# GpSimd constant set-up: ordering of the last fills of the step and bias-selector tiles

A Trainium2 kernel in raw Bass, reviewed for correctness before it was run.

## The reference

~~~python
import numpy as np
import jax
import jax.numpy as jnp
def _softmax(x, axis=-1):
    return jax.nn.softmax(x, axis=axis)
def _gelu(x):
    return jax.nn.gelu(x, approximate=True)
def _silu(x):
    return jax.nn.silu(x)
def _sigmoid(x):
    return jax.nn.sigmoid(x)
def _layernorm(x, axis=-1, eps=1e-05):
    m = jnp.mean(x, axis=axis, keepdims=True)
    v = jnp.var(x, axis=axis, keepdims=True)
    return (x - m) / jnp.sqrt(v + eps)
def _scatter_add(tgt, idx, src, axis=0):
    return tgt.at[idx].add(src)
def _segment_sum(src, seg, n):
    return jax.ops.segment_sum(src, seg, n)
kernel_name = 'mk_macaron_d1_jaxref_r8_c54fbb'
def setup_inputs(seed: int=0):
    np.random.seed(seed)
    _w = jnp.asarray
    def _L0_attn_setup():
        import jax, jax.numpy as jnp
        import numpy as np
        key = jax.random.key(seed)
        ks = jax.random.split(key, 5)
        B, T, D = (4, 512, 128)
        x = jax.random.normal(ks[0], (B, T, D), dtype=jnp.float32)
        Wqkv = jax.random.normal(ks[1], (D, 3 * D), dtype=jnp.float32) * D ** (-0.5)
        bqkv = jax.random.normal(ks[2], (3 * D,), dtype=jnp.float32) * 0.02
        Wout = jax.random.normal(ks[3], (D, D), dtype=jnp.float32) * D ** (-0.5)
        bout = jax.random.normal(ks[4], (D,), dtype=jnp.float32) * 0.02
        return {'x': x, 'Wqkv': Wqkv, 'bqkv': bqkv, 'Wout': Wout, 'bout': bout}
    _L0_attn_in = _L0_attn_setup()
    def _L0_ffn_setup():
        import jax, jax.numpy as jnp
        import numpy as np
        N_EMBD = 128
        NUM_EXPERTS = 8
        TOP_K = 2
        D_FF = 4 * N_EMBD
        B, S = (4, 256)
        key = jax.random.key(seed)
        ks = jax.random.split(key, 7)
        scale = lambda fan_in: 1.0 / np.sqrt(fan_in)
        x = jax.random.normal(ks[0], (B, S, N_EMBD), dtype=jnp.float32)
        W_router = jax.random.normal(ks[1], (N_EMBD, NUM_EXPERTS), dtype=jnp.float32) * scale(N_EMBD)
        b_router = jnp.zeros((NUM_EXPERTS,), dtype=jnp.float32)
        W1 = jax.random.normal(ks[2], (NUM_EXPERTS, N_EMBD, D_FF), dtype=jnp.float32) * scale(N_EMBD)
        b1 = jnp.zeros((NUM_EXPERTS, D_FF), dtype=jnp.float32)
        W2 = jax.random.normal(ks[3], (NUM_EXPERTS, D_FF, N_EMBD), dtype=jnp.float32) * scale(D_FF)
        b2 = jnpp = jnp.zeros((NUM_EXPERTS, N_EMBD), dtype=jnp.float32)
        return {'x': x, 'W_router': W_router, 'b_router': b_router, 'W1': W1, 'b1': b1, 'W2': W2, 'b2': b2}
    _L0_ffn_in = _L0_ffn_setup()
    _d = {'L0_attn_x': _L0_attn_in['x'], 'L0_attn_Wqkv': _L0_attn_in['Wqkv'], 'L0_attn_bqkv': _L0_attn_in['bqkv'], 'L0_attn_Wout': _L0_attn_in['Wout'], 'L0_attn_bout': _L0_attn_in['bout'], 'L0_ffn_W_router': _L0_ffn_in['W_router'], 'L0_ffn_b_router': _L0_ffn_in['b_router'], 'L0_ffn_W1': _L0_ffn_in['W1'], 'L0_ffn_b1': _L0_ffn_in['b1'], 'L0_ffn_W2': _L0_ffn_in['W2'], 'L0_ffn_b2': _L0_ffn_in['b2']}
    _x0 = _d['L0_attn_x']
    _d['L0_attn_x'] = jax.random.normal(jax.random.fold_in(jax.random.key(seed), 1), (4, 512, 128), dtype=_x0.dtype)
    del _x0
    return _d
def reference(L0_attn_x, L0_attn_Wqkv, L0_attn_bqkv, L0_attn_Wout, L0_attn_bout, L0_ffn_W_router, L0_ffn_b_router, L0_ffn_W1, L0_ffn_b1, L0_ffn_W2, L0_ffn_b2):
    def _L0_attn_ref(x, Wqkv, bqkv, Wout, bout):
        import jax, jax.numpy as jnp
        import numpy as np
        qkv = jnp.einsum('btd,de->bte', x, Wqkv) + bqkv
        q, k, v = jnp.split(qkv, 3, axis=-1)
        q = q / jnp.linalg.norm(q, axis=-1, keepdims=True)
        k = k / jnp.linalg.norm(k, axis=-1, keepdims=True)
        kv = jnp.sum(k * v, axis=-2, keepdims=True)
        out = q * kv
        return jnp.einsum('btd,de->bte', out, Wout) + bout
    def _L0_ffn_ref(x, W_router, b_router, W1, b1, W2, b2):
        import jax, jax.numpy as jnp
        import numpy as np
        N_EMBD = 128
        NUM_EXPERTS = 8
        TOP_K = 2
        D_FF = 4 * N_EMBD
        B, S = (4, 256)
        Bv, Sv, D = x.shape
        flat_x = x.reshape(-1, D)
        T = flat_x.shape[0]
        logits = flat_x @ W_router + b_router
        top_vals, top_idx = jax.lax.top_k(logits, TOP_K)
        neg_inf = jnp.full_like(logits, -jnp.inf)
        sparse_logits = neg_inf.at[jnp.arange(T)[:, None], top_idx].set(top_vals)
        router_weights = jax.nn.softmax(sparse_logits, axis=-1)
        final_output = jnp.zeros_like(flat_x)
        for e in range(NUM_EXPERTS):
            expert_mask = jnp.any(top_idx == e, axis=-1)
            h = jax.nn.relu(flat_x @ W1[e] + b1[e])
            y = h @ W2[e] + b2[e]
            w = router_weights[:, e] * expert_mask.astype(x.dtype)
            final_output = final_output + y * w[:, None]
        return final_output.reshape(Bv, Sv, D)
    x = L0_attn_x
    x = x + 0.5 * _L0_ffn_ref(_layernorm(x, axis=-1), L0_ffn_W_router, L0_ffn_b_router, L0_ffn_W1, L0_ffn_b1, L0_ffn_W2, L0_ffn_b2)
    x = x + _L0_attn_ref(_layernorm(x, axis=-1), L0_attn_Wqkv, L0_attn_bqkv, L0_attn_Wout, L0_attn_bout)
    x = x + 0.5 * _L0_ffn_ref(_layernorm(x, axis=-1), L0_ffn_W_router, L0_ffn_b_router, L0_ffn_W1, L0_ffn_b1, L0_ffn_W2, L0_ffn_b2)
    return x
_drawn_inputs = setup_inputs
def setup_inputs(seed=0):
    import zlib
    import numpy as np
    out = dict(_drawn_inputs(seed))
    spreads = {'L0_ffn_b_router': (0.0, 0.1), 'L0_ffn_b1': (0.0, 0.1), 'L0_ffn_b2': (0.0, 0.1)}
    factors = {'L0_attn_bqkv': 2.812}
    for name, (base, spread) in spreads.items():
        noise = np.random.default_rng([zlib.crc32(name.encode()), seed]).standard_normal(out[name].shape)
        drawn = base * np.exp(spread * noise) if base else spread * noise
        out[name] = jnp.asarray(drawn.astype(out[name].dtype))
    for name, factor in factors.items():
        out[name] = (out[name] * factor).astype(out[name].dtype)
    return out
~~~

## The kernel before

This version failed with a data race:

~~~text
RaceCondition: Serialization hazard (Pool instruction with Q7 core 2 writing SBUF partitions 32-47 then Pool instruction with Q7 core 0 writing SBUF partitions 32-47): the earlier instruction is Pool instruction #20 and engine Pool is only synchronized with Pool instructions through #19 when the current instruction issues; two Q7 cores both reading, or both writing, the same 16 SBUF partitions at the same time can corrupt data and hang the Pool engine (seen on trn2 hardware). Make the Pool engine wait for the earlier instruction's completion before it issues the current one.
Earlier instruction:
I-265 :  PL Memset wait:S[consts]>=14 out=[dt.float32@steps_set:[[8, 128], [1, 1]]] mode=Const constant=3212836864  update:S[consts]++1
Current instruction:
I-267 :  PL Memset out=[dt.float16@pick2_set+4096:[[128, 1], [1, 128]]] mode=Const constant=21504  update:S[consts]++1
~~~

Parts that the change does not touch are left out, as marked.

~~~python
from contextlib import ExitStack
import concourse.bass as bass
from concourse import mybir
P = 128
F32 = mybir.dt.float32
F16 = mybir.dt.float16
I32 = mybir.dt.int32
ALU = mybir.AluOpType
ACT = mybir.ActivationFunctionType
AX_X = mybir.AxisListType.X
EPS = 1e-5
W1_SCALE = 16.0
W2_SCALE = 64.0
FAR = -3.0e38
OFFSET = 0.5
UNITS = [(0, (0,)), (0, (1, 2)), (0, (3,)), (1, (0,)), (1, (1,)), (1, (2,)), (1, (3,))]
def macaron(nc, x, w_qkv, b_qkv, w_out, b_out, w_router, b_router, w1, b1, w2, b2, out):
    BATCH, SEQ, D = x.shape
    E, _, FF = w1.shape
    CH = FF // P
    TB = SEQ // P
    NT = BATCH * TB
    LAYERS = 2
    GROUP = TB * D
    AHEAD = 2
    assert D == P
    U = len(UNITS)
    tiles = [E + (2 * SEQ * len(bs) - E) // P for _, bs in UNITS]
    first = [sum(tiles[:u]) for u in range(U + 1)]
    MAXT = max(tiles)
    KMAX = max(len(bs) for _, bs in UNITS) * TB
    unit_of = {(l, b): u for u, (l, bs) in enumerate(UNITS) for b in bs}
    units_in = [sum(l == k for l, _ in UNITS) for k in range(LAYERS)]
    ROUTE_LEN, PICK_LEN, ATT_LEN = 11, 7, 27
# ... lines 35 to 40 left out
    GAP = 18
# ... lines 42 to 62 left out
    TICKS = max(final.values()) + 8
# ... lines 64 to 69 left out
    x_rows = [nc.dram_tensor(f"x_rows{u}", (tiles[u] * P, 2 * D), F16, kind="Internal").ap() for u in range(U)]
    y_rows = [nc.dram_tensor(f"y_rows{u}", (tiles[u] * P, D), F32, kind="Internal").ap() for u in range(U)]
    with ExitStack() as ctx:
        def sb(name, shape, dt=F32):
            return ctx.enter_context(nc.sbuf_tensor(name, shape, dt))
        def sem(name):
            return ctx.enter_context(nc.semaphore(name))
        bank = [ctx.enter_context(nc.psum_tensor(f"bank{i}", [P, 512], F32)) for i in range(8)]
# ... lines 78 to 119 left out
        t0 = sb("t0", [P, NT, E])
        t1 = sb("t1", [P, NT, E])
        t2 = sb("t2", [P, E, E])
        t3 = sb("t3", [P, MAXT, E - 1])
        t4 = sb("t4", [P, E, KMAX])
        t5 = sb("t5", [P, 2, NT, E])
        top = sb("top", [P, 2, NT])
        pr = sb("pr", [P, NT])
        oh = sb("oh", [P, 2, NT, E])
        mask16 = sb("mask16", [P, NT, E], F16)
        til = sb("til", [P, E])
        start_t = sb("start_t", [P, E])
        base = sb("base", [P, NT, E])
        slot_f = sb("slot_f", [P, 2, NT])
        eid_f = sb("eid_f", [P, MAXT])
        slot_i = sb("slot_i", [P, LAYERS, 2, NT], I32)
        eid = sb("eid", [P, U, MAXT], I32)
        dlt = sb("dlt", [P, LAYERS, NT])
        ex = sb("ex", [P, LAYERS, NT])
        den = sb("den", [P, NT])
        wgt = sb("wgt", [P, LAYERS, 2, NT])
        xT = [sb(f"xT{i}", [P, 2, MAXT * P], F16) for i in range(3)]
        h_s = sb("h_s", [P, 3, 2, FF], F16)
        y_sb = [sb(f"y_sb{i}", [P, MAXT, D]) for i in range(2)]
        pairs = sb("pairs", [P, E * FF])
        assert E * FF >= 8 * GROUP
        b1_row = pairs[0:1, 0:E * FF]
        part, kxv, v_sb, res_b = (pairs[:, 2 * k * GROUP:2 * (k + 1) * GROUP].rearrange("p (b t d) -> p b t d", b=2, t=TB)
                                  for k in range(4))
        k_sq = sb("k_sq", [P, 2, D])
        wout_b = sb("wout_b", [P, 2, D])
        kv_sum = sb("kv_sum", [P, BATCH])
        a_mv = sb("a_mv", [P, NT, 2])
        a_stats = sb("a_stats", [P, NT, 6])
        a_sq = sb("a_sq", [P, 3, NT])
        a_root = sb("a_root", [P, 3, NT])
        a_rstd = sb("a_rstd", [P, 3, NT])
        a_level = sb("a_level", [P, NT])
        a_shift = sb("a_shift", [P, NT])
        assert E * FF >= 8 * GROUP and E * CH * D >= 2 * BATCH * GROUP
        w1_room = w1_raw[:, :, :].rearrange("p e f -> p (e f)")
        w2_room = w2_raw[:, :, :, :].rearrange("p e c d -> p (e c d)")
        a_xn = w1_room[:, 0:2 * GROUP].rearrange("p (b t d) -> p b t d", b=2, t=TB)
        a_xT = w1_room[:, 2 * GROUP:4 * GROUP].rearrange("p (b n) -> p b n", b=2)
        q32 = w1_room[:, 4 * GROUP:6 * GROUP].rearrange("p (b n) -> p b n", b=2)
        q_sq = w1_room[:, 6 * GROUP:8 * GROUP].rearrange("p (b n) -> p b n", b=2)
        back = w2_room[:, 0:2 * BATCH * GROUP].rearrange("p (b c t d) -> p b c t d", b=BATCH, c=2, t=TB)
        x_in = [sem(f"x_in{b}") for b in range(BATCH)]
        wr_in = sem("wr_in")
        b1_in = sem("b1_in")
        qkv_in = sem("qkv_in")
        wo_in = sem("wo_in")
        b2_in = sem("b2_in")
        w1_in = [sem(f"w1_in{e}") for e in range(E)]
        w2_in = [sem(f"w2_in{e}") for e in range(E)]
        consts = sem("consts")
        wr_ps = sem("wr_ps")
        wr_ok = sem("wr_ok")
        qkv_ps = sem("qkv_ps")
        qkv_ok = sem("qkv_ok")
        w1_ps = sem("w1_ps")
        w1_hi = sem("w1_hi")
        w1_lo = sem("w1_lo")
        w2_hi = sem("w2_hi")
        w2_lo = sem("w2_lo")
        b2_hi = sem("b2_hi")
        b2_ok = sem("b2_ok")
        r_var = sem("r_var")
        r_dev = sem("r_dev")
        r_s = sem("r_s")
        r_xn = sem("r_xn")
        r_hi = sem("r_hi")
        r_lo = sem("r_lo")
        r_T = sem("r_T")
        r_xT = sem("r_xT")
        r_lg = sem("r_lg")
        r_lgc = sem("r_lgc")
        r_mask = sem("r_mask")
        r_dlt = sem("r_dlt")
        r_pre = sem("r_pre")
        r_base = sem("r_base")
        r_slot = sem("r_slot")
        r_eid = sem("r_eid")
        r_ex = sem("r_ex")
        s_done = [sem(f"s_done{u}") for u in range(U)]
        CHUNK = 5
        x_ld = [[sem(f"x_ld{i}_{c}") for c in range((MAXT + CHUNK - 1) // CHUNK)] for i in range(3)]
        e_up = sem("e_up")
        e_hi = sem("e_hi")
        e_lo = sem("e_lo")
        e_down = sem("e_down")
        e_y = sem("e_y")
        y_st = [sem(f"y_st{u}") for u in range(U)]
        c_got = [sem(f"c_got{b}") for b in range(BATCH)]
        c_part = sem("c_part")
        c_done = sem("c_done")
        a_var = sem("a_var")
        a_dev = sem("a_dev")
        a_s = sem("a_s")
        a_rb = sem("a_rb")
        a_n = sem("a_n")
        a_T = sem("a_T")
        a_xTc = sem("a_xTc")
        a_kvm = sem("a_kvm")
        a_q = sem("a_q")
        a_v = sem("a_v")
        a_kxv = sem("a_kxv")
        a_kk = sem("a_kk")
        a_rk = sem("a_rk")
        a_qe = sem("a_qe")
        a_p = sem("a_p")
        a_sum = sem("a_sum")
        a_rq = sem("a_rq")
        a_w = sem("a_w")
        a_y = sem("a_y")
        a_res = sem("a_res")
        chain = sem("chain")
        out_st = sem("out_st")
        def order(l, b):
            return l * BATCH + b
        def cols(l, b):
            return slice(order(l, b) * TB, order(l, b) * TB + TB)
        def span(u):
            bs = UNITS[u][1]
            return slice(bs[0] * TB, (bs[-1] + 1) * TB)
        def chunks(u):
            return [(k, min(k + CHUNK, tiles[u])) for k in range(0, tiles[u], CHUNK)]
        def stores(u):
            return (tiles[u] + 1) // 2
        block = ctx.enter_context(nc.Block())
        @block.sync
        def _(sp):
            def row(ap):
                return ap.rearrange("(a n) -> a n", a=1)
            sp.dma_start(res[:, 0:TB, :], x_v[0]).then_inc(x_in[0], 16)
            sp.dma_start(wr[:, :], w_router).then_inc(wr_in, 16)
            sp.dma_start(br_row[:, :], row(b_router)).then_inc(wr_in, 16)
            sp.dma_start(b1_row[:, :], b1.rearrange("(a e) f -> a (e f)", a=1)).then_inc(b1_in, 16)
            for e in range(E):
                sp.dma_start(w1_raw[:, e, :], w1[e]).then_inc(w1_in[e], 16)
                sp.dma_start(w2_raw[:, e, :, :], w2[e].rearrange("(c p) d -> p c d", p=P)).then_inc(w2_in[e], 16)
                if e in (0, 1, 2):
                    b = e + 1
                    sp.dma_start(res[:, b * TB:(b + 1) * TB, :], x_v[b]).then_inc(x_in[b], 16)
                if e == 1:
                    for half in (0, 32):
                        sp.dma_start(b2_raw[half:half + 1, :], b2.rearrange("(a e) d -> a (e d)", a=1)).then_inc(b2_in, 16)
            sp.dma_start(wqkv[:, :], w_qkv).then_inc(qkv_in, 16)
            sp.dma_start(bqkv_row[:, :], row(b_qkv)).then_inc(qkv_in, 16)
            sp.dma_start(wout[:, :], w_out).then_inc(wo_in, 16)
            sp.dma_start(b_o[:, :], row(b_out).to_broadcast((P, D))).then_inc(wo_in, 16)
            def load_sorted(u):
                sp.wait_ge(s_done[u], 16 * 2 * TB * len(UNITS[u][1]))
                if u >= 3:
                    sp.wait_ge(e_up, first[u - 2])
                for c, (k, m) in enumerate(chunks(u)):
                    sp.dma_start_transpose(xT[u % 3][:, :, k * P:m * P], x_rows[u][k * P:m * P, :]).then_inc(x_ld[u % 3][c], 16)
            def store_rows(u, k, m):
                sp.wait_ge(e_y, first[u] + m)
                sp.dma_start(y_rows[u][k * P:m * P, :].rearrange("(j p) d -> p j d", p=P), y_sb[u % 2][:, k:m, :]).then_inc(y_st[u], 16)
            def store_out(b):
                sp.wait_ge(c_done, order(1, b) + 1)
                sp.dma_start(out_v[b], res[:, b * TB:(b + 1) * TB, :]).then_inc(out_st, 16)
            for n in range(TICKS):
                for u in due(n, begin, -2):
                    load_sorted(u)
                if n in down_at:
                    u, j = down_at[n]
                    if j % 2 or j == tiles[u] - 1:
                        store_rows(u, j - j % 2, j + 1)
                for b in due(n, final, 5):
                    store_out(b)
            sp.wait_ge(out_st, 16 * BATCH)
        @block.gpsimd
        def _(pool):
            g = nc.gpsimd
            g.memset(ident[:, :], 0.0).then_inc(consts, 1)
            g.memset(ones16[:, :], 1.0).then_inc(consts, 1)
            g.memset(ones[:, :], 1.0).then_inc(consts, 1)
            g.memset(ones_e[:, :, :], 1.0).then_inc(consts, 1)
            g.memset(lift[:, :], 1.0 / (D * OFFSET)).then_inc(consts, 1)
            g.memset(pick2[:, :], 0.0).then_inc(consts, 1)
            g.memset(b2_s[:, :, :], 0.0).then_inc(consts, 1)
            pool.wait_ge(consts, 7)
            g.affine_select(out=ident[:, :], in_=ident[:, :], compare_op=ALU.not_equal, fill=1.0, base=0,
                            pattern=[[-1, P]], channel_multiplier=1).then_inc(consts, 1)
            pool.wait_ge(consts, 8)
            g.tensor_scalar(centre[:, :], ident[:, :], -1.0 / D, None, ALU.add).then_inc(consts, 1)
            g.affine_select(out=before16[:, :], in_=ones16[:, :], compare_op=ALU.is_gt, fill=0.0, base=0,
                            pattern=[[1, P]], channel_multiplier=-1).then_inc(consts, 1)
            g.affine_select(out=before_e[:, :, :], in_=ones_e[:, :, :], compare_op=ALU.is_gt, fill=0.0, base=0,
                            pattern=[[1, E], [-1, E]], channel_multiplier=0).then_inc(consts, 1)
            g.iota(iota_tile[:, :], [[1, MAXT]], base=0, channel_multiplier=0,
                   allow_small_or_imprecise_dtypes=True).then_inc(consts, 1)
            g.iota(prio[:, :], [[-1, E]], base=E, channel_multiplier=0,
                   allow_small_or_imprecise_dtypes=True).then_inc(consts, 1)
            g.iota(steps[:, :], [[P, KMAX]], base=0, channel_multiplier=0,
                   allow_small_or_imprecise_dtypes=True).then_inc(consts, 1)
            pool.wait_ge(consts, 14)
            g.memset(steps[:, 0:1], -1.0).then_inc(consts, 1)
            g.memset(pick2[0:1, :], W1_SCALE * W2_SCALE / 16.0).then_inc(consts, 1)
            g.memset(pick2[32:33, :], W1_SCALE * W2_SCALE / 16.0).then_inc(consts, 1)
            def scatter(u):
                l, bs = UNITS[u]
                pool.wait_ge(r_lo, order(l, bs[-1]) + 1)
                pool.wait_ge(r_slot, u + 1)
                for t in range(bs[0] * TB, (bs[-1] + 1) * TB):
                    for c in range(2):
                        g.indirect_dma_start(x_rows[u], bass.IndirectOffsetOnAxis(ap=slot_i[:, l, c, t:t + 1], axis=0),
                                             x_s[:, t, :, :].rearrange("p h d -> p (h d)"), None,
                                             bounds_check=tiles[u] * P - 1, oob_is_err=False).then_inc(s_done[u], 16)
            def gather(u):
                l, bs = UNITS[u]
                pool.wait_ge(y_st[u], 16 * stores(u))
                for b in bs:
                    if l:
                        pool.wait_ge(c_done, order(0, b) + 1)
                    else:
                        pool.wait_ge(w2_lo, E)
                    for t in range(TB):
                        for c in range(2):
                            g.indirect_dma_start(back[:, b, c, t, :], None, y_rows[u],
                                                 bass.IndirectOffsetOnAxis(ap=slot_i[:, l, c, b * TB + t:b * TB + t + 1], axis=0)
                                                 ).then_inc(c_got[b], 16)
            for n in range(TICKS):
                for u in due(n, pick, PICK_LEN):
                    scatter(u)
                for u in range(U):
                    if n == begin[u] + 2 * tiles[u] + 5:
                        gather(u)
        @block.scalar
        def _(act):
            s = nc.scalar
            def weight_up_hi(e):
                act.wait_ge(w1_ps, e + 1)
                s.activation(w1_s[:, e, 0, :], (ps_b, ps_c)[e % 2][:, :], ACT.Copy, scale=W1_SCALE).then_inc(w1_hi, 1)
            def weight_down_hi(e):
                act.wait_ge(w2_in[e], 16)
                s.activation(w2_s[:, e, :, 0, :], w2_raw[:, e, :, :], ACT.Copy, scale=W2_SCALE).then_inc(w2_hi, 1)
            def fold_router():
                act.wait_ge(wr_ps, 1)
                s.activation(wr_c[:, :], ps_d[:, 0:E], ACT.Copy).then_inc(wr_ok, 1)
            def fold_qkv():
                act.wait_ge(qkv_ps, 1)
                s.activation(wqkv_c[:, :], ps_a[:, 0:3 * D], ACT.Copy).then_inc(qkv_ok, 1)
            def split_b2():
                act.wait_ge(b2_in, 32)
                act.wait_ge(consts, 17)
                s.activation(b2_s[0:1, :, :].rearrange("p e d -> p (e d)"), b2_raw[0:1, :], ACT.Copy, scale=16.0).then_inc(b2_hi, 1)
                s.activation(b2_s[32:33, :, :].rearrange("p e d -> p (e d)"), b2_raw[32:33, :], ACT.Copy, scale=16.0).then_inc(b2_hi, 1)
            def route_root(l, b):
                act.wait_ge(r_var, order(l, b) + 1)
                s.activation(root[:, cols(l, b)], sq[:, cols(l, b)], ACT.Sqrt).then_inc(r_dev, 1)
            def route_norm(l, b, t):
                i = order(l, b)
                if t == 0:
                    act.wait_ge(r_s, i + 1)
                    if i >= 2:
                        act.wait_ge(r_T, i - 1)
                        act.wait_ge(r_lo, i - 1)
                for k in (t, t + 1):
                    r = s.activation(xn[:, i % 2, k, :], res[:, b * TB + k, :], ACT.Identity,
                                     scale=rstd[:, i * TB + k:i * TB + k + 1], bias=shift[:, i * TB + k:i * TB + k + 1])
                if t:
                    r.then_inc(r_xn, 1)
            def route_hi(l, b):
                i = order(l, b)
                act.wait_ge(r_xn, i + 1)
                if l:
                    act.wait_ge(s_done[unit_of[(0, b)]], 16 * 2 * TB * len(UNITS[unit_of[(0, b)]][1]))
                s.activation(x_s[:, b * TB:(b + 1) * TB, 0, :], xn[:, i % 2, :, :], ACT.Copy).then_inc(r_hi, 1)
            def route_xT(l, b):
                i = order(l, b)
                act.wait_ge(r_T, i + 1)
                if i >= 2:
                    act.wait_ge(r_lg, i - 1)
                s.activation(xnT[:, i % 2, :], ps_d[:, :], ACT.Copy).then_inc(r_xT, 1)
            def shares(l):
                act.wait_ge(r_dlt, sum(units_in[:l + 1]))
                s.activation(ex[:, l, :], dlt[:, l, :], ACT.Exp).then_inc(r_ex, 1)
            def hidden(u, j):
                q = first[u] + j
                act.wait_ge(e_up, q + 1)
                if q >= 3:
                    act.wait_ge(e_down, q - 2)
                s.activation(h_s[:, q % 3, 0, :], up_ps[q % 3][:, :], ACT.Relu).then_inc(e_hi, 1)
            def expert_out(u, j):
                q = first[u] + j
                act.wait_ge(e_down, q + 1)
                if u >= 2:
                    act.wait_ge(y_st[u - 2], 16 * stores(u - 2))
                s.activation(y_sb[u % 2][:, j, :], down_ps[:, 0:D], ACT.Copy, scale=1.0 / (W1_SCALE * W2_SCALE)).then_inc(e_y, 1)
            def att_root(b):
                act.wait_ge(a_var, b + 1)
                s.activation(a_root[:, 0, b * TB:(b + 1) * TB], a_sq[:, 0, b * TB:(b + 1) * TB], ACT.Sqrt).then_inc(a_dev, 1)
            def att_norm(b, t):
                if t == 0:
                    act.wait_ge(a_s, b + 1)
                    if b >= 2:
                        act.wait_ge(a_T, b - 1)
                    else:
                        act.wait_ge(w1_ps, E)
                for k in (t, t + 1):
                    i = b * TB + k
                    r = s.activation(a_xn[:, b % 2, k, :], res[:, i, :], ACT.Identity,
                                     scale=a_rstd[:, 0, i:i + 1], bias=a_shift[:, i:i + 1])
                if t:
                    r.then_inc(a_n, 1)
            def att_xT(b):
                act.wait_ge(a_T, b + 1)
                if b >= 2:
                    act.wait_ge(a_q, b - 1)
                s.activation(a_xT[:, b % 2, :], ps_a[:, :], ACT.Copy).then_inc(a_xTc, 1)
            def att_v(b, h):
                act.wait_ge(a_kvm, 2 * b + h + 1)
                if b >= 2:
                    act.wait_ge(a_kxv, 2 * (b - 2) + h + 1)
                s.activation(v_sb[:, b % 2, 2 * h:2 * h + 2, :],
                             (ps_b, ps_c)[h][:, :].rearrange("p (t n) -> p t n", t=2)[:, :, D:2 * D], ACT.Copy).then_inc(a_v, 1)
            def att_kk(b, h):
                for t in (2 * h, 2 * h + 1):
                    act.wait_ge(a_kxv, 2 * b + h + 1)
                    r = s.activation(k_sq[:, t % 2, :], (ps_b, ps_c)[h][:, (t % 2) * 2 * D:(t % 2) * 2 * D + D], ACT.Square,
                                     accum_out=a_sq[:, 1, b * TB + t:b * TB + t + 1])
                r.then_inc(a_kk, 1)
            def att_rk(b):
                act.wait_ge(a_kk, 2 * b + 2)
                s.activation(a_root[:, 1, b * TB:(b + 1) * TB], a_sq[:, 1, b * TB:(b + 1) * TB], ACT.Sqrt).then_inc(a_rk, 1)
            def att_q(b):
                act.wait_ge(a_q, b + 1)
                if b >= 2:
                    act.wait_ge(a_y, b - 1)
                s.activation(q32[:, b % 2, :], ps_a[:, :], ACT.Copy).then_inc(a_qe, 1)
            def att_qq(b):
                s.activation(q_sq[:, b % 2, :], ps_a[:, :], ACT.Square).then_inc(a_qe, 1)
            def att_rq(b):
                act.wait_ge(a_sum, b + 1)
                s.activation(a_root[:, 2, b * TB:(b + 1) * TB], ps_b[:, 0:TB], ACT.Sqrt).then_inc(a_rq, 1)
            fold_router()
            for n in range(TICKS):
                for l, starts in ((0, route0), (1, route1)):
                    for b in due(n, starts, 3):
                        route_root(l, b)
                    for b in due(n, starts, 5):
                        route_norm(l, b, 0)
                    for b in due(n, starts, 6):
                        route_norm(l, b, 2)
                    for b in due(n, starts, 7):
                        route_hi(l, b)
                    for b in due(n, starts, 8):
                        route_xT(l, b)
                for e in due(n, weight_at, 1):
                    weight_up_hi(e)
                    weight_down_hi(e)
                    if e == 1:
                        split_b2()
                    if e == E - 1:
                        fold_qkv()
                for b in due(n, att, 8):
                    att_root(b)
                for b in due(n, att, 10):
                    att_norm(b, 0)
                for b in due(n, att, 11):
                    att_norm(b, 2)
                for b in due(n, att, 13):
                    att_xT(b)
                for b in due(n, att, 15):
                    att_v(b, 0)
                for b in due(n, att, 16):
                    att_v(b, 1)
                for b in due(n, att, 17):
                    att_q(b)
                for b in due(n, att, 18):
                    att_qq(b)
                    att_kk(b, 0)
                for b in due(n, att, 19):
                    att_kk(b, 1)
                for b in due(n, att, 20):
                    att_rk(b)
                for b in due(n, att, 22):
                    att_rq(b)
                if n == share0:
                    shares(0)
                if n == share1:
                    shares(1)
                if n in up_at:
                    hidden(*up_at[n])
                if n in down_at:
                    expert_out(*down_at[n])
        @block.vector
        def _(dve):
            v = nc.vector
            count = [0]
            def link(ins):
                count[0] += 1
                ins.then_inc(chain, 1)
                dve.wait_ge(chain, count[0])
            def weight_up_lo(e):
                dve.wait_ge(w1_hi, e + 1)
                v.scalar_tensor_tensor(out=w1_s[:, e, 1, :], in0=(ps_b, ps_c)[e % 2][:, :], scalar=W1_SCALE, in1=w1_s[:, e, 0, :],
                                       op0=ALU.mult, op1=ALU.subtract).then_inc(w1_lo, 1)
            def weight_down_lo(e):
# ... lines 522 to 556 left out
            def choose(u, c):
                l, bs = UNITS[u]
                tt = span(u)
                N = len(bs) * TB
# ... lines 561 to 578 left out
            def place(u):
                l, bs = UNITS[u]
                tt = span(u)
                N = len(bs) * TB
# ... lines 583 to 591 left out
            def place_slots(u):
                l, bs = UNITS[u]
                tt = span(u)
                N = len(bs) * TB
# ... lines 596 to 678 left out
            def att_out(b, h):
# ... lines 680 to 687 left out
                if h:
                    r.then_inc(a_res, 1)
                    dve.wait_ge(a_res, b + 1)
            dve.wait_ge(consts, 17)
            for n in range(TICKS):
                for l, starts in ((0, route0), (1, route1)):
# ... lines 694 to 753 left out
        def _(pe):
            mm = nc.tensor.matmul
            def fold_router():
                pe.wait_ge(consts, 17)
                pe.wait_ge(wr_in, 32)
                mm(ps_d[:, 0:E], centre[:, :], wr[:, :], start=True, stop=False)
# ... lines 760 to 792 left out
            def count_up(u):
                N = len(UNITS[u][1]) * TB
# ... lines 795 to 913 left out
_INS = ['L0_attn_x', 'L0_attn_Wqkv', 'L0_attn_bqkv', 'L0_attn_Wout', 'L0_attn_bout', 'L0_ffn_W_router',
        'L0_ffn_b_router', 'L0_ffn_W1', 'L0_ffn_b1', 'L0_ffn_W2', 'L0_ffn_b2']
def kernel(**inputs):
# ... lines 917 to 922 left out
    for name in _INS:
        a = _np.ascontiguousarray(inputs[name])
        arrays[f"in_{name}"] = a
        args.append(nc.dram_tensor(f"in_{name}", a.shape, _mybir.dt.from_np(a.dtype), kind="ExternalInput").ap())
    args.append(nc.dram_tensor("out_0", inputs['L0_attn_x'].shape, _mybir.dt.float32, kind="ExternalOutput").ap())
# ... lines 928 to 931 left out
~~~

## The change

The Pool engine builds the kernel's constant tiles once, ahead of routing, expert and attention work. The change makes the Pool engine wait for the fill of the first `steps` column before it writes the selector rows of `pick2`, and for the first selector row before it writes the second. With that, the two single-row fills of `pick2` are ordered with every earlier Pool instruction, whichever Q7 core serves them. The final `consts` count stays 17, so no consumer changes.

~~~diff
--- before.py
+++ after.py
@@ -316,9 +316,11 @@
             g.iota(steps[:, :], [[P, KMAX]], base=0, channel_multiplier=0,
                    allow_small_or_imprecise_dtypes=True).then_inc(consts, 1)
             pool.wait_ge(consts, 14)
             g.memset(steps[:, 0:1], -1.0).then_inc(consts, 1)
+            pool.wait_ge(consts, 15)
             g.memset(pick2[0:1, :], W1_SCALE * W2_SCALE / 16.0).then_inc(consts, 1)
+            pool.wait_ge(consts, 16)
             g.memset(pick2[32:33, :], W1_SCALE * W2_SCALE / 16.0).then_inc(consts, 1)
             def scatter(u):
                 l, bs = UNITS[u]
                 pool.wait_ge(r_lo, order(l, bs[-1]) + 1)
~~~

## The check

The check is the build for the chip, then a run in the instruction-level simulator with its race detector on. The run must end, and the outputs must be finite and agree with the reference within bounds. The ways it can end:

A. it passes
B. a data race: two accesses to the same memory (SBUF, PSUM or DRAM) that nothing orders, a PSUM bank conflict among them
C. a semaphore race: a wait that different increments can meet, or an increment or clear that is not ordered with a wait and can change what the wait sees
D. deadlock or hang: instructions wait on each other for ever, whether the build finds the cycle, the simulator stops, or the run times out
E. NaN or inf turns up in an output or on the way
F. wrong values: finite, but they differ from the reference by more than the check allows
G. a read of memory that was never written or still holds another tile's data, or an access out of bounds
H. the build refuses the kernel: no space, an operand or instruction that the hardware rules do not allow, or a check of the builder such as low-precision accumulation
I. the chip stops the program with an error

## The review, before the run

**The reported hazard.** I-265 is `g.memset(steps[:, 0:1], -1.0)` on all 128 partitions, where core 2 writes partitions 32-47. I-267 is the fill of `pick2[32:33, :]`, one partition starting at 32. The message says core 0 serves it. Two cores could thus write one 16-partition group at once, with nothing ordering them. The Trainium skill's GPSIMD Engine Reference states the rule: consecutive Pool instructions are no barrier between Q7 cores, and a wait on the producer's completion semaphore orders them.

**Counting `consts`.**
- Seven memsets bring it to 7, and `affine_select` on `ident` to 8.
- `centre`, `before16`, `before_e` and three iotas bring it to 14.
- The `steps` memset makes 15, `pick2[0:1]` makes 16, `pick2[32:33]` makes 17.
- `pool.wait_ge(consts, 15)` follows the fifteenth producer in program order, and `pool.wait_ge(consts, 16)` follows the sixteenth. Neither waits for a later increment, so Pool cannot block itself.
- At wait 15 only the `steps` memset can supply the last increment, since the sixteenth producer has not issued. The same holds at 16. Every visible increment of `consts` is on Pool.

**Is the hazard closed?** When I-267 issues, Pool has seen 16, which includes I-265 and I-266. The pair I-265 and I-266 was not reported: both use core 0 on partitions 0-15. It is now ordered as well. Earlier Pool fills shown start at partition 0, so the core-to-partition mapping agrees among them, and the checker had passed them.

**The next Pool work.** I-267 has core 0 on partitions 32-47 and no Pool wait directly after it. What follows is `scatter`, which first takes `pool.wait_ge(r_lo, ...)` and `pool.wait_ge(r_slot, u + 1)`. DVE runs `dve.wait_ge(consts, 17)` before its tick loop, so routing results follow I-267. No further Pool compute instruction appears in the shown block.

**Consumers of the constants.** PE `fold_router` waits for 17. ACT `split_b2` waits for 17 and for `b2_in` 32, which two 16-count DMAs supply. It writes `b2_s` rows 0 and 32 after the zero fill. The selector value is 16·64/16 = 64, exact in fp16 (the dump's 21504 is 0x5400), and with 16·b2 it gives the W1_SCALE·W2_SCALE factor removed by `expert_out`.

**Buffers used again (visible code).**
- `tiles` is [15, 23, 15, 15, 15, 15, 15]. `xT[u % 3]` is reloaded after `e_up >= first[u - 2]`, the end of unit u-3.
- `h_s[q % 3]` waits for `e_down >= q - 2`, so the down matmul of tile q-3 is finished.
- `y_sb[u % 2]` waits for all 16·stores(u-2). The store condition issues exactly (tiles+1)//2 DMAs.
- `back` lies over `w2_raw`. Layer 0 gathers wait for `w2_lo` E, layer 1 for the matching `c_done`.
- `a_xn` lies over `w1_raw` and waits for `w1_ps` E, then for `a_T`.
- `s_done[u]` receives 16·2·TB·len(bs), the value `load_sorted` awaits.
- DMA transposes are shown only on SP, hence one stream.

**Numerics and shapes.** The change moves no value, shape or dtype. Padding rows of `x_rows` may never be scattered. Tokens stay on separate rows in `y_rows`, and `gather` fetches only slots given by `slot_i`. The edit does not alter this.

**Least trusted.** The earlier run stopped in the preamble, so that report says nothing about later code. Large parts of DVE and PE are omitted, including DVE's `split_b2` step, the reuse of `pairs` after `b1_row`, and PSUM bank hand-offs. A second unordered pair there would surface only now.

Chances: A 0.77, B 0.10, C 0.02, D 0.02, E 0.02, F 0.03, G 0.02, H 0.01, I 0.01.

Forecast: A

## The result

The version produced NaN or inf.

~~~text
NonfiniteError: x_rows0 has 67072 nan elements, 40.9375%
~~~

## The repair

A later version passed the same check. Against the failing version:

~~~diff
--- before.py
+++ after.py
@@ -61,19 +61,21 @@
     share0 = pick[units_in[0] - 1] + PICK_LEN
     share1 = spread
     TICKS = max(final.values()) + 8
     up_at = {begin[u] + 2 * j: (u, j) for u in range(U) for j in range(tiles[u])}
     down_at = {begin[u] + 2 * j + 2 * AHEAD + 1: (u, j) for u in range(U) for j in range(tiles[u])}
     def due(n, starts, k):
         return [i for i, t in starts.items() if n - t == k]
     x_v = x.rearrange("b (p j) d -> b p j d", j=TB)
     out_v = out.rearrange("b (p j) d -> b p j d", j=TB)
-    x_rows = [nc.dram_tensor(f"x_rows{u}", (tiles[u] * P, 2 * D), F16, kind="Internal").ap() for u in range(U)]
+    ROOMS = 2
+    room_tiles = [max(tiles[u] for u in range(U) if u % ROOMS == r) for r in range(ROOMS)]
+    x_rows = [nc.dram_tensor(f"x_rows{r}", (room_tiles[r] * P, 2 * D), F16, kind="Internal").ap() for r in range(ROOMS)]
     y_rows = [nc.dram_tensor(f"y_rows{u}", (tiles[u] * P, D), F32, kind="Internal").ap() for u in range(U)]
     with ExitStack() as ctx:
         def sb(name, shape, dt=F32):
             return ctx.enter_context(nc.sbuf_tensor(name, shape, dt))
         def sem(name):
             return ctx.enter_context(nc.semaphore(name))
         bank = [ctx.enter_context(nc.psum_tensor(f"bank{i}", [P, 512], F32)) for i in range(8)]
         up_ps = bank[0:3]
         down_ps = bank[3]
@@ -140,19 +142,19 @@
         wgt = sb("wgt", [P, LAYERS, 2, NT])
         xT = [sb(f"xT{i}", [P, 2, MAXT * P], F16) for i in range(3)]
         h_s = sb("h_s", [P, 3, 2, FF], F16)
         y_sb = [sb(f"y_sb{i}", [P, MAXT, D]) for i in range(2)]
         pairs = sb("pairs", [P, E * FF])
         assert E * FF >= 8 * GROUP
         b1_row = pairs[0:1, 0:E * FF]
         part, kxv, v_sb, res_b = (pairs[:, 2 * k * GROUP:2 * (k + 1) * GROUP].rearrange("p (b t d) -> p b t d", b=2, t=TB)
                                   for k in range(4))
-        k_sq = sb("k_sq", [P, 2, D])
+        k_sq = sb("k_sq", [P, 2 * TB, D])
         wout_b = sb("wout_b", [P, 2, D])
         kv_sum = sb("kv_sum", [P, BATCH])
         a_mv = sb("a_mv", [P, NT, 2])
         a_stats = sb("a_stats", [P, NT, 6])
         a_sq = sb("a_sq", [P, 3, NT])
         a_root = sb("a_root", [P, 3, NT])
         a_rstd = sb("a_rstd", [P, 3, NT])
         a_level = sb("a_level", [P, NT])
         a_shift = sb("a_shift", [P, NT])
@@ -167,18 +169,20 @@
         x_in = [sem(f"x_in{b}") for b in range(BATCH)]
         wr_in = sem("wr_in")
         b1_in = sem("b1_in")
         qkv_in = sem("qkv_in")
         wo_in = sem("wo_in")
         b2_in = sem("b2_in")
         w1_in = [sem(f"w1_in{e}") for e in range(E)]
         w2_in = [sem(f"w2_in{e}") for e in range(E)]
         consts = sem("consts")
+        blank = sem("blank")
+        x_blank = [sem(f"x_blank{r}") for r in range(ROOMS)]
         wr_ps = sem("wr_ps")
         wr_ok = sem("wr_ok")
         qkv_ps = sem("qkv_ps")
         qkv_ok = sem("qkv_ok")
         w1_ps = sem("w1_ps")
         w1_hi = sem("w1_hi")
         w1_lo = sem("w1_lo")
         w2_hi = sem("w2_hi")
         w2_lo = sem("w2_lo")
@@ -252,34 +256,39 @@
             def row(ap):
                 return ap.rearrange("(a n) -> a n", a=1)
             sp.dma_start(res[:, 0:TB, :], x_v[0]).then_inc(x_in[0], 16)
             sp.dma_start(wr[:, :], w_router).then_inc(wr_in, 16)
             sp.dma_start(br_row[:, :], row(b_router)).then_inc(wr_in, 16)
             sp.dma_start(b1_row[:, :], b1.rearrange("(a e) f -> a (e f)", a=1)).then_inc(b1_in, 16)
             for e in range(E):
                 sp.dma_start(w1_raw[:, e, :], w1[e]).then_inc(w1_in[e], 16)
                 sp.dma_start(w2_raw[:, e, :, :], w2[e].rearrange("(c p) d -> p c d", p=P)).then_inc(w2_in[e], 16)
+                if e < ROOMS:
+                    if e == 0:
+                        sp.wait_ge(blank, 1)
+                    sp.dma_start(x_rows[e].rearrange("(p j) d -> p (j d)", p=P),
+                                 y_sb[0][:, 0:room_tiles[e], :].rearrange("p j d -> p (j d)").bitcast(F16)).then_inc(x_blank[e], 16)
                 if e in (0, 1, 2):
                     b = e + 1
                     sp.dma_start(res[:, b * TB:(b + 1) * TB, :], x_v[b]).then_inc(x_in[b], 16)
                 if e == 1:
                     for half in (0, 32):
                         sp.dma_start(b2_raw[half:half + 1, :], b2.rearrange("(a e) d -> a (e d)", a=1)).then_inc(b2_in, 16)
             sp.dma_start(wqkv[:, :], w_qkv).then_inc(qkv_in, 16)
             sp.dma_start(bqkv_row[:, :], row(b_qkv)).then_inc(qkv_in, 16)
             sp.dma_start(wout[:, :], w_out).then_inc(wo_in, 16)
             sp.dma_start(b_o[:, :], row(b_out).to_broadcast((P, D))).then_inc(wo_in, 16)
             def load_sorted(u):
                 sp.wait_ge(s_done[u], 16 * 2 * TB * len(UNITS[u][1]))
                 if u >= 3:
                     sp.wait_ge(e_up, first[u - 2])
                 for c, (k, m) in enumerate(chunks(u)):
-                    sp.dma_start_transpose(xT[u % 3][:, :, k * P:m * P], x_rows[u][k * P:m * P, :]).then_inc(x_ld[u % 3][c], 16)
+                    sp.dma_start_transpose(xT[u % 3][:, :, k * P:m * P], x_rows[u % ROOMS][k * P:m * P, :]).then_inc(x_ld[u % 3][c], 16)
             def store_rows(u, k, m):
                 sp.wait_ge(e_y, first[u] + m)
                 sp.dma_start(y_rows[u][k * P:m * P, :].rearrange("(j p) d -> p j d", p=P), y_sb[u % 2][:, k:m, :]).then_inc(y_st[u], 16)
             def store_out(b):
                 sp.wait_ge(c_done, order(1, b) + 1)
                 sp.dma_start(out_v[b], res[:, b * TB:(b + 1) * TB, :]).then_inc(out_st, 16)
             for n in range(TICKS):
                 for u in due(n, begin, -2):
                     load_sorted(u)
@@ -319,21 +328,26 @@
             g.memset(steps[:, 0:1], -1.0).then_inc(consts, 1)
             pool.wait_ge(consts, 15)
             g.memset(pick2[0:1, :], W1_SCALE * W2_SCALE / 16.0).then_inc(consts, 1)
             pool.wait_ge(consts, 16)
             g.memset(pick2[32:33, :], W1_SCALE * W2_SCALE / 16.0).then_inc(consts, 1)
             def scatter(u):
                 l, bs = UNITS[u]
                 pool.wait_ge(r_lo, order(l, bs[-1]) + 1)
                 pool.wait_ge(r_slot, u + 1)
+                if u < ROOMS:
+                    pool.wait_ge(x_blank[u], 16)
+                else:
+                    for c in range(len(chunks(u - ROOMS))):
+                        pool.wait_ge(x_ld[(u - ROOMS) % 3][c], 16 * ((u - ROOMS) // 3 + 1))
                 for t in range(bs[0] * TB, (bs[-1] + 1) * TB):
                     for c in range(2):
-                        g.indirect_dma_start(x_rows[u], bass.IndirectOffsetOnAxis(ap=slot_i[:, l, c, t:t + 1], axis=0),
+                        g.indirect_dma_start(x_rows[u % ROOMS], bass.IndirectOffsetOnAxis(ap=slot_i[:, l, c, t:t + 1], axis=0),
                                              x_s[:, t, :, :].rearrange("p h d -> p (h d)"), None,
                                              bounds_check=tiles[u] * P - 1, oob_is_err=False).then_inc(s_done[u], 16)
             def gather(u):
                 l, bs = UNITS[u]
                 pool.wait_ge(y_st[u], 16 * stores(u))
                 for b in bs:
                     if l:
                         pool.wait_ge(c_done, order(0, b) + 1)
                     else:
@@ -402,18 +416,21 @@
             def hidden(u, j):
                 q = first[u] + j
                 act.wait_ge(e_up, q + 1)
                 if q >= 3:
                     act.wait_ge(e_down, q - 2)
                 s.activation(h_s[:, q % 3, 0, :], up_ps[q % 3][:, :], ACT.Relu).then_inc(e_hi, 1)
             def expert_out(u, j):
                 q = first[u] + j
                 act.wait_ge(e_down, q + 1)
+                if u == 0:
+                    for r in range(ROOMS):
+                        act.wait_ge(x_blank[r], 16)
                 if u >= 2:
                     act.wait_ge(y_st[u - 2], 16 * stores(u - 2))
                 s.activation(y_sb[u % 2][:, j, :], down_ps[:, 0:D], ACT.Copy, scale=1.0 / (W1_SCALE * W2_SCALE)).then_inc(e_y, 1)
             def att_root(b):
                 act.wait_ge(a_var, b + 1)
                 s.activation(a_root[:, 0, b * TB:(b + 1) * TB], a_sq[:, 0, b * TB:(b + 1) * TB], ACT.Sqrt).then_inc(a_dev, 1)
             def att_norm(b, t):
                 if t == 0:
                     act.wait_ge(a_s, b + 1)
@@ -433,21 +450,23 @@
                     act.wait_ge(a_q, b - 1)
                 s.activation(a_xT[:, b % 2, :], ps_a[:, :], ACT.Copy).then_inc(a_xTc, 1)
             def att_v(b, h):
                 act.wait_ge(a_kvm, 2 * b + h + 1)
                 if b >= 2:
                     act.wait_ge(a_kxv, 2 * (b - 2) + h + 1)
                 s.activation(v_sb[:, b % 2, 2 * h:2 * h + 2, :],
                              (ps_b, ps_c)[h][:, :].rearrange("p (t n) -> p t n", t=2)[:, :, D:2 * D], ACT.Copy).then_inc(a_v, 1)
             def att_kk(b, h):
+                if b >= 2:
+                    act.wait_ge(a_kk, 2 * b - 2)
                 for t in (2 * h, 2 * h + 1):
                     act.wait_ge(a_kxv, 2 * b + h + 1)
-                    r = s.activation(k_sq[:, t % 2, :], (ps_b, ps_c)[h][:, (t % 2) * 2 * D:(t % 2) * 2 * D + D], ACT.Square,
+                    r = s.activation(k_sq[:, (b % 2) * TB + t, :], (ps_b, ps_c)[h][:, (t % 2) * 2 * D:(t % 2) * 2 * D + D], ACT.Square,
                                      accum_out=a_sq[:, 1, b * TB + t:b * TB + t + 1])
                 r.then_inc(a_kk, 1)
             def att_rk(b):
                 act.wait_ge(a_kk, 2 * b + 2)
                 s.activation(a_root[:, 1, b * TB:(b + 1) * TB], a_sq[:, 1, b * TB:(b + 1) * TB], ACT.Sqrt).then_inc(a_rk, 1)
             def att_q(b):
                 act.wait_ge(a_q, b + 1)
                 if b >= 2:
                     act.wait_ge(a_y, b - 1)
@@ -684,18 +703,19 @@
                     dve.wait_ge(a_rb, b + 1)
                     dve.wait_ge(a_w, b + 1)
                 for t in (2 * h, 2 * h + 1):
                     k = b * TB + t
                     r = v.scalar_tensor_tensor(out=res[:, k, :], in0=ps_c[:, t * D:(t + 1) * D], scalar=a_rstd[:, 2, k:k + 1],
                                                in1=res_b[:, b % 2, t, :], op0=ALU.mult, op1=ALU.add)
                 if h:
                     r.then_inc(a_res, 1)
                     dve.wait_ge(a_res, b + 1)
+            v.memset(y_sb[0][:, 0:max(room_tiles), :], 0.0).then_inc(blank, 1)
             dve.wait_ge(consts, 17)
             for n in range(TICKS):
                 for l, starts in ((0, route0), (1, route1)):
                     for b in due(n, starts, 0):
                         route_stats(l, b)
                     for b in due(n, starts, 2):
                         route_var(l, b)
                     for b in due(n, starts, 4):
                         route_scale(l, b)
~~~

## Which parts matter

Each of these was run through the same check:

- only the part of the repair at lines 70 to 70 (from `x_rows = [nc.dram_tensor(f"x_rows{u}", (tiles[u] * P, 2 * D), F16, kin`) of the failing version: was refused by the build ("IndexError: list index out of range /   line 932, in kernel: macaron(nc, *args) /   line 252, in macaron: @block.sync")
- the repair without its part at lines 261 to 261 (from `if e in (0, 1, 2):`) of the failing version: deadlocked ("DeadlockException: Deadlock detected! / simulate(): machine quiescent with 20 timeline(s) still parked — deadlock: /   core 0 I-14570: parked on SemWait { wait: SyncWait { sync_type: semaphore, id: 164, ant_name: Some("x_ld0_0"), wait_mode: sem_ge_imm, wait_value: Some(16), wait_reg: None }, receive_overhead_ns: 12 }")
- the repair without its part at lines 276 to 330 (from `sp.dma_start_transpose(xT[u % 3][:, :, k * P:m * P], x_rows[u][k * P:m`) of the failing version: was refused by the build ("IndexError: list index out of range /   line 945, in kernel: macaron(nc, *args) /   line 254, in macaron: @block.sync")
- the repair without its part at lines 411 to 411 (from `if u >= 2:`) of the failing version: passed the check
- the repair without its part at lines 442 to 693 (from `for t in (2 * h, 2 * h + 1):`) of the failing version: deadlocked ("DeadlockException: Deadlock detected! / simulate(): machine quiescent with 28 timeline(s) still parked — deadlock: /   core 0 I-1677: parked on SemWait { wait: SyncWait { sync_type: semaphore, id: 101, ant_name: Some("x_in1"), wait_mode: sem_ge_imm, wait_value: Some(16), wait_reg: None }, receive_overhead_ns: 7 }")

## Why

**The fault.** The buffers `x_rows{u}` are DRAM tensors of `kind="Internal"`, and no visible line fills them before the scatter. `scatter(0)` is the only visible writer of `x_rows0`. It issues TB·2 = 8 indirect DMAs of 128 rows each, so it names at most 1024 rows. The tensor has `tiles[0] * P` rows. With `tiles[0]` = 8 + (2·512 − 8)//128 = 15, that is 1920 rows. At least 896 rows therefore stay unwritten for any input, because the tile count allows for every expert's group being rounded up to whole tiles.

`load_sorted(0)` nevertheless reads every row: `chunks(0)` is (0,5), (5,10), (10,15), and each chunk goes through `sp.dma_start_transpose(xT[u % 3][:, :, k * P:m * P], x_rows[u][k * P:m * P, :])`. The simulator fills memory that was never written with NaN.

**The numbers.** 67072 / 0.409375 = 163840 = 640 · 256, which is one five-tile chunk of 2·D columns. The NaN count is 67072 / 256 = 262 whole rows, so 378 of the 640 rows had been scattered. Whole rows missing from one chunk fits the padding pattern. The size fits any of the three chunks. Issue order points to the first.

**The edit.** The two added `consts` waits have nothing to do with this. They did their work: the first load waits for `s_done[0]`, which only `scatter(0)` raises, after the constant fills in Pool order. The earlier run stopped at those fills, so this older fault had not been reached.

**What the repair does.** DVE zeroes `y_sb[0]` and raises `blank`. SP copies those zeros over both rooms and raises `x_blank[r]`. The first scatter into each room waits for `x_blank[u]`. Only two rooms are kept, so later units inherit finite rows from units before them. `scatter(u)` for u ≥ 2 waits until the loads of unit u−2 are done. Padding rows then hold zeros or old finite values. Every row read has been written, so the undefined read is removed and not merely hidden from the checker. The padding is still computed on, and `gather` fetches only rows named in `slot_i`.

**The runs of parts.**
- The two-room declaration alone, and the repair without the indexing and scatter part, both end in `IndexError` in the sync block. That fits `x_rows[u]` on a list of two.
- Without the blanking DMAs, nothing raises `x_blank`. `scatter(0)` waits for it before its first DMA, so `s_done[0]` never rises and SP stops in `load_sorted(0)`. The wait on `x_ld0_0` is downstream of that.
- Without the part at lines 442 to 693, the `blank` memset is gone. SP waits for `blank` before the `x_in[1]` load, which matches the parked wait on `x_in1`.
- Without the `x_blank` wait in `expert_out`, the check passed. That wait protects the zeros in `y_sb[0]` while SP reads them, but this check does not need it. That does not show the wait to be redundant on a chip.

The other four runs show that the pieces they split depend on each other. None of them blanks the rows with the old seven buffers kept, so the need for two rooms is not shown. Zeroing all seven `x_rows` before their scatters would be a simpler form, not run.

**Not settled.** The wider `k_sq` and the added `a_kk` wait touch attention scratch, not `x_rows`, so they cannot cure this message. Apart from the run of line 70 alone, which did not build, the added wait and the new `k_sq` index were dropped only together with the memset, and the wider declaration was not dropped. Whether they cure a later failure is not shown, since the failing run ended before it could tell.

## On a chip

The code suggests little harm to the output: on a chip the padding rows would hold whatever bytes were in DRAM, and `gather` reads back only rows named in `slot_i`. That rests on tokens staying separate through the expert matmuls, whose lines are left out; nothing shown says what unwritten DRAM holds on a chip.

## The review in hindsight

The review was right about the edit: the counts 15 and 16 are met only by the intended fills, and the run got past the old hazard.

It also found the faulty place and let it go: "Padding rows of `x_rows` may never be scattered. Tokens stay on separate rows in `y_rows`, and `gather` fetches only slots given by `slot_i`. The edit does not alter this." This assumes that NaN matters only if it reaches an output. The check stops on NaN on the way, here in the source of a DMA. That the edit leaves it unchanged is no defence, since the review itself notes that the earlier run stopped in the preamble.

"May never" was also too weak. The review had listed `tiles` as 15 for unit 0. Eight scatters of 128 rows write at most 1024 of 1920 rows, and `load_sorted` reads all 1920. That arithmetic shows unwritten rows being read for every input, from visible lines. The review gave E and G 0.02 each and named the omitted DVE and PE code as least trusted, while this lay in the shown Pool and SP code.

## What to carry to other kernels

When a scatter fills a buffer sized for the worst case and a later copy reads all of it, compare rows written with rows read. If fewer are written, something must initialise the rest before the read, even when no result uses it, because this check also stops on NaN on the way. A fill that covers the scattered rows too must have completed before the scatter starts. After a failure early in a kernel, treat every later line as untested: a correct fix there may only expose an older fault.
